# A change to a kernel

A Trainium2 kernel in raw Bass. Each change is traced through the code before it is run; then its result is given, and at the end why.

## The inputs

From the reference program:

~~~python
kernel_name = 'mk_conv_preact_d2_conv_nchw128_1a9ae1'
~~~

The reference program's inputs, by name, type and shape:

~~~text
x: float32 [16, 128, 64, 64]
L0_conv_g_pos: float32 [3, 128, 128, 3, 3]
L0_conv_g_neg: float32 [3, 128, 128, 3, 3]
L0_conv_bias: float32 [128]
L0_conv_input_factor: float32 []
L0_conv_output_factor: float32 []
L1_conv_Wq: float32 [64, 128]
L1_conv_Wk: float32 [64, 128]
L1_conv_Wv: float32 [64, 128]
L1_conv_B: float32 [64, 64]
L1_conv_Wm: float32 [128, 64]
~~~

## The kernel

This version passes the check below. Parts that the changes do not touch are left out, as marked.

~~~python
from contextlib import ExitStack
import concourse.bass as bass
from concourse import mybir
ALU = mybir.AluOpType
ACT = mybir.ActivationFunctionType
F32 = mybir.dt.float32
F16 = mybir.dt.float16
P = 128
B, H, W = 16, 64, 64
NP = 3
IC = 64
GROUP = 4
EPS = 1e-5
ROWS = 16
NG = H // ROWS
PX = ROWS * W
HALF = PX // 2
TP = ROWS // 2
PW = W + 2
STEPS = NG * NP
# ... lines 21 to 23 left out
ALPHA = 0.1 * C * C
KAPPA = 1023.0 / (LEVELS + ALPHA * LEVELS ** 3)
WSCALE = 64.0
STEP = 2.0 ** -8
ADC = C * 0.01 / STEP / (KAPPA * WSCALE)
CLIP = 16.0 / STEP
ROUND = 1.5 * 2.0 ** 23
ADC_SCALE = (2 * ADC, ADC, ADC)
ADC_ROUND = (2 * ROUND, ROUND, -ROUND)
ADC_CLIP = (2 * CLIP, CLIP, CLIP)
def conv_layers_kernel(nc, x, g_pos, g_neg, bias, in_factor, out_factor, Wq, Wk, Wv, Bm, Wm, out):
# ... lines 35 to 39 left out
    with ctx:
        def sb(name, shape, dt=F32):
            return ctx.enter_context(nc.sbuf_tensor(name, shape, dt))
        def sem(name):
            return ctx.enter_context(nc.semaphore(name))
        xs = [sb(f"xs{i}", [P, H * W]) for i in range(2)]
        x1 = sb("x1", [P, 2, H * W])
        fh = sb("fh", [P, H + 2, PW], F16)
        fl = sb("fl", [P, H + 2, PW], F16)
# ... lines 49 to 51 left out
        WH = sb("WH", [P, NP, 3, 4, P], F16)
        WL = sb("WL", [P, NP, 3, 4, P], F16)
        lv = [sb(f"lv{i}", [P, PX]) for i in range(2)]
# ... lines 55 to 71 left out
        zh = work("zh", F16, PX)
        zl = work("zl", F16, PX)
        ek = work("ek", F32, HALF)
# ... lines 75 to 86 left out
        rs = two("rs", [P, 1])
        sc1 = sb("sc1", [P, 1])
        bi1 = sb("bi1", [P, 1])
        bi2 = sb("bi2", [P, 1])
        wqkv = [sb(f"wqkv{i}", [P, 3 * IC], F16) for i in range(2)]
        eb2 = sb("eb2", [P, P])
        wmh = sb("wmh", [P, P], F16)
        wml = [sb(f"wml{i}", [P, P], F16) for i in range(2)]
# ... lines 95 to 100 stand in the diff
        outf = sb("outf", [P, 1])
        fin = sb("fin", [P, 1])
        CK = P * 9
        gp = x1[:, 0, 0:NP * CK]
# ... lines 105 to 113 stand in the diff
        loaded = [sem(f"loaded{g}") for g in range(NG)]
# ... lines 115 to 123 stand in the diff
        w_done = sem("w_done")
        zeroed = sem("zeroed")
        b_exp = sem("b_exp")
        small_turned = sem("small_turned")
        small_high = sem("small_high")
        small_done = sem("small_done")
        mid_ready = sem("mid_ready")
        m2_copied = sem("m2_copied")
# ... lines 132 to 137 stand in the diff
        biased = sem("biased")
        first_done = sem("first_done")
# ... lines 140 to 147 left out
        th_ready = sem("th_ready")
        tl_ready = sem("tl_ready")
        stats_in = [sem("stats_in0"), sem("stats_in1")]
# ... lines 151 to 155 left out
        gvar = [sem("gvar0"), sem("gvar1")]
        pool_step = [sem("pool_step0"), sem("pool_step1")]
        scale_made = sem("scale_made")
        scale_ready = sem("scale_ready")
        z_scale = sem("z_scale")
# ... lines 161 to 166 stand in the diff
        nd_ready = sem("nd_ready")
        rec_ready = sem("rec_ready")
# ... lines 169 to 175 left out
        def waits_apart(eng, *waits):
            values = [v if isinstance(v, int) else eng.to_reg(v) for _, v in waits]
# ... lines 178 to 183 stand in the diff
            eng.tensor_tensor(t[:, 0, rows, :], d[0], d[2], ALU.subtract)
# ... lines 185 to 203 stand in the diff
                cols = slice(g * PX, (g + 1) * PX)
                sp.dma_start(xs[parity][:, cols].rearrange("p (a n) -> p a n", a=1),
                             x_v[:, bass.ds(image, 1), cols]).then_inc(loaded[g], 16)
            def store(image, parity, k):
                sp.wait_ge(second_done, nth(image, NG, k))
                cols = slice(k * PX, (k + 1) * PX)
# ... lines 210 to 221 stand in the diff
            sp.dma_start(wqk_in[0:IC, :], Wq).then_inc(small_loaded, 16)
            sp.dma_start(wqk_in[IC:P, :], Wk).then_inc(small_loaded, 16)
            sp.dma_start(wv_in[0:IC, :], Wv).then_inc(small_loaded, 16)
            sp.wait_ge(zeroed, 1)
            sp.dma_start(bm_in[0:IC, 0:IC], Bm).then_inc(small_loaded, 16)
            sp.dma_start(bm_in[IC:P, IC:P], Bm).then_inc(small_loaded, 16)
# ... lines 228 to 240 stand in the diff
                        sp.wait_ge(first_done, nth(p, NG, g))
                        load(p + 2, parity, g)
                    if prev:
                        store(p - 1, 1 - parity, g)
            phases(sp, phase)
            for k in range(NG):
# ... lines 247 to 269 stand in the diff
                    wh, wl = WH[:, plane, y, j, :], WL[:, plane, y, j, :]
                    th, tl = TH[parity][:, j, rows, y:y + W], TL[parity][:, j, rows, y:y + W]
                    nc.tensor.matmul(out, wh, th, start=fresh and y == 0, stop=False,
                                     skip_group_check=True)
                    nc.tensor.matmul(out, wh, tl, start=False, stop=False, skip_group_check=True)
# ... lines 275 to 294 stand in the diff
                                 start=True, stop=True).then_inc(grouped[which], 1)
            def project(bank, cols, w):
                high, low = (t[:, cols * IC:(cols + 1) * IC] for t in wqkv)
                for m, (lhsT, rhs) in enumerate(((high, zh[w]), (low, zh[w]), (high, zl[w]))):
                    for h in range(2):
                        last = nc.tensor.matmul(bank[h * IC:(h + 1) * IC, :], lhsT,
                                                rhs[:, h * HALF:(h + 1) * HALF], start=m == 0,
                                                stop=m == 2, skip_group_check=True)
# ... lines 303 to 309 stand in the diff
                    pe.wait_ge(gvar[0], nth(image, 1, 0, -2))
                if w:
                    pe.wait_ge(rounded, STEPS * B)
                project(banks[w][0], 1, w)
                project(banks[w][1], 2, w).then_inc(kv_ready, 1)
            def numerator_denominator(image, k, w):
                pe.wait_ge(exp_ready, nth(image, NG, k))
                nc.tensor.matmul(banks[w][0], eb2[:, :], ek[w], start=True, stop=True)
                pe.wait_ge(ekv_ready, nth(image, NG, k))
                nc.tensor.matmul(banks[w][1], eb2[:, :], ekv[w], start=True, stop=True).then_inc(nd_ready, 1)
            def queries(image, k, w):
                pe.wait_ge(rec_ready, nth(image, NG, k))
                project(banks[w][0], 0, w).then_inc(q_ready, 1)
            def mix(image, k, w):
                pe.wait_ge(o_low, nth(image, NG, k))
                for h, src in ((0, sa[w]), (1, sbb[w])):
                    out = banks[w][1 - h]
# ... lines 327 to 373 stand in the diff
                b = q % 2
                if not (isinstance(image, int) and image == 0 and q < 2):
                    act.wait_ge(fl_ready, nth(image, NG, q - 2))
                    act.wait_ge(fh_ready, nth(image, NG, q - 2))
                nc.scalar.activation(lv[b][:, :], xs[parity][:, q * PX:(q + 1) * PX], ACT.Identity,
                                     bias=bi1[:, :], scale=sc1[:, :]).then_inc(leveled, 1)
            def cubic(image, q):
                b = q % 2
                act.wait_ge(quantised, nth(image, NG, q))
                nc.scalar.activation(lv[b][:, :], nn[:, :], ACT.Square).then_inc(squared, 1)
                act.wait_ge(squared, nth(image, NG, q))
                nc.scalar.activation(lv[b][:, :], lv[b][:, :], ACT.Identity, bias=KAPPA,
                                     scale=KAPPA * ALPHA).then_inc(cubed, 1)
# ... lines 387 to 391 left out
            def adc_round(p, n, first_image):
# ... lines 393 to 396 left out
                nc.scalar.activation(u[i][:, :, :].rearrange("p (t e) w -> p e t w", e=2),
                                     pairs[n % 3][:, :, :].rearrange("p e (t w) -> p e t w", w=W),
                                     ACT.Identity, bias=ADC_ROUND[i],
                                     scale=ADC_SCALE[i]).then_inc(rounded, 1)
# ... lines 401 to 403 left out
            def z_high(image, parity, k, w):
# ... lines 405 to 408 left out
                nc.scalar.activation(zh[w], x1[:, parity, k * PX:(k + 1) * PX], ACT.Identity,
                                     bias=bi2[:, :], scale=rs[1][:, :]).then_inc(zh_ready, 1)
            def exponent(image, k, w):
                act.wait_ge(kv_ready, nth(image, NG, k))
                nc.scalar.activation(ek[w], banks[w][0], ACT.Exp, scale=1.0 / WSCALE).then_inc(exp_ready, 1)
            def gated_high(image, k, w):
# ... lines 415 to 427 stand in the diff
                        add_bias(p, parity, n // NP)
                    if prev and cur and n in (3, 5, 7, 9):
                        z_high(p - 1, 1 - parity, (n - 3) // 2, 0)
                    if nxt and n >= 4 and n % 2 == 0:
                        level(p + 1, 1 - parity, (n - 4) // 2)
# ... lines 433 to 436 left out
                    if nxt and n >= 5 and n % 2 == 1:
                        cubic(p + 1, (n - 5) // 2)
                if not cur and prev:
                    for k in range(NG):
                        z_high(p - 1, 1 - parity, k, k)
                    for stage in (exponent, gated_high):
# ... lines 443 to 489 stand in the diff
                    c = 2 * g + h
                    last = nc.vector.bn_stats(st[:, c, :], src[:, c * HALF:(c + 1) * HALF])
                last.then_inc(stats_in[which], 1)
                if g == NG - 1:
                    waits_apart(dve, (stats_in[which], nth(image, NG, NG - 1)))
                    nc.vector.bn_aggr(mv[which][:, :], st[:, :, :].rearrange("p a b -> p (a b)")
                                      ).then_inc(aggregated[which], 1)
            def group_moments(which, image):
                dve.wait_ge(grouped[which], nth(image, 1, 0))
                nc.vector.bn_stats(gst[which][:, :], L[which][:, 0:GROUP]).then_inc(gstats[which], 1)
                waits_apart(dve, (gstats[which], nth(image, 1, 0)))
                nc.vector.bn_aggr(gmv[which][:, :], gst[which][:, :]).then_inc(gmean[which], 1)
                dve.wait_ge(gmean[which], nth(image, 1, 0))
                nc.vector.tensor_scalar(gv[which][:, :], L[which][:, GROUP:GROUP + 1], 1.0 / GROUP, gmv[which][:, 1:2],
                                        ALU.mult, ALU.add).then_inc(gvar[which], 1)
            def stats_x(image, parity, g):
                dve.wait_ge(loaded[g], nth(image, 16, 15))
                channel_stats(0, xs[parity], image, g)
            def quantise(image, q):
                b = q % 2
                dve.wait_ge(leveled, nth(image, NG, q))
                nc.vector.tensor_scalar(lv[b][:, :], lv[b][:, :], ROUND, ROUND - LEVELS, ALU.add, ALU.max
                                        ).then_inc(clip_lo, 1)
                dve.wait_ge(clip_lo, nth(image, NG, q))
                nc.vector.tensor_scalar(nn[:, :], lv[b][:, :], ROUND + LEVELS, ROUND, ALU.min, ALU.subtract
                                        ).then_inc(quantised, 1)
            def split_f(image, q):
# ... lines 517 to 523 left out
                rows = slice(1 + q * ROWS, 1 + (q + 1) * ROWS)
                nc.vector.tensor_scalar(fh[:, rows, 1:1 + W], lv[b][:, :].rearrange("p (r w) -> p r w", w=W),
                                        ROUND, ROUND, ALU.add, ALU.subtract).then_inc(fh_ready, 1)
            def rows_high(image, parity, g):
                dve.wait_ge(fh_ready, nth(image, NG, min(g + 1, NG - 1)))
                if not (isinstance(image, int) and image < 2):
                    dve.wait_ge(conv_ready, nth(image, STEPS, STEPS - 1, 2))
                winograd_rows(nc.vector, fh, TH[parity], g).then_inc(th_ready, 1)
            def mix_middle(p, n):
                pair, m = pairs[n % 3], m2
                dve.wait_ge(m2_copied, nth(p, STEPS, n))
# ... lines 535 to 548 stand in the diff
                                               op0=ALU.subtract, op1=ALU.add).then_inc(combined, 1)
                dve.wait_ge(combined, nth(p, NG, g))
                dve.wait_ge(biased, nth(p, NG, g))
                if g == 0 and not (isinstance(p, int) and p < 2):
# ... lines 553 to 564 left out
            def ratio(image, k, w):
                dve.wait_ge(nd_ready, nth(image, NG, k))
                nc.vector.reciprocal(rec[w], banks[w][0]).then_inc(rec_ready, 1)
                dve.wait_ge(rec_ready, nth(image, NG, k))
                nc.vector.tensor_tensor(rec[w], banks[w][1], rec[w], ALU.mult).then_inc(ratio_ready, 1)
# ... lines 570 to 579 left out
            def second_residual(image, parity, k, w):
                dve.wait_ge(mix_ready, nth(image, NG, k))
                for h in range(2):
                    xh = x1[:, parity, (2 * k + h) * HALF:(2 * k + h + 1) * HALF]
# ... lines 584 to 614 stand in the diff
                    if cur and n in (2, 3):
                        rows_high(p, parity, n)
                    if nxt and n in (5, 7, 9, 11):
                        quantise(p + 1, (n - 5) // 2)
                    if nxt and n in (6, 8, 10):
# ... lines 620 to 628 stand in the diff
                        ratio(p - 1, k, k)
                    for k in range(NG):
                        gate(p - 1, k, k)
                    for k in range(NG):
# ... lines 633 to 662 stand in the diff
                nc.gpsimd.tensor_copy(gin[which][:, GROUP:GROUP + 1], mv[which][:, 1:2]).then_inc(spread[which], 1)
            def inverse_std(which, image):
                s = pool_step[which]
                waits_apart(pool, (gvar[which], nth(image, 1, 0)))
                nc.gpsimd.tensor_scalar(rs[which][:, :], gv[which][:, :], EPS, None, ALU.add).then_inc(s, 1)
                pool.wait_ge(s, nth(image, 2, 0))
                nc.gpsimd.tensor_tensor(rs[which][:, :], rs[which][:, :], mhalf[:, :], ALU.pow).then_inc(s, 1)
            def scale_x(image):
# ... lines 671 to 678 left out
            def scale_z(image):
                inverse_std(1, image)
                waits_apart(pool, (pool_step[1], nth(image, 2, 1)))
                nc.gpsimd.tensor_scalar(bi2[:, :], gmv[1][:, 0:1], rs[1][:, :], -1.0, ALU.mult, ALU.mult
                                        ).then_inc(z_scale, 1)
# ... lines 684 to 696 stand in the diff
                                            ).then_inc(zl_ready, 1)
            def low_part(image, q):
                pool.wait_ge(fh_ready, nth(image, NG, q))
                rows = slice(1 + q * ROWS, 1 + (q + 1) * ROWS)
                if q == 0 and not (isinstance(image, int) and image == 0):
                    pool.wait_ge(tl_ready, nth(image, NG, NG - 1, 1))
                nc.gpsimd.tensor_tensor(fl[:, rows, 1:1 + W], lv[q % 2][:, :].rearrange("p (r w) -> p r w", w=W),
                                        fh[:, rows, 1:1 + W], ALU.subtract).then_inc(fl_ready, 1)
            def rows_low(image, parity, g):
                pool.wait_ge(fl_ready, nth(image, NG, min(g + 1, NG - 1)))
# ... lines 707 to 744 stand in the diff
_OUT = ((B, P, H, W), "float32")
# ... lines 746 to 761 left out
~~~

## The check

Each version is built for the chip and then run in the instruction-level simulator with its race detector on. The run must end, and the outputs must be finite and agree with the reference within bounds. A version can fail by a data race, a semaphore race, a deadlock, NaN or inf, wrong values, a read of memory that it has not written, or a refusal by the build. The simulator fills memory that was never written with NaN and refuses most reads of bytes that still belong to an earlier tile.

## Change 1, to the kernel above

~~~diff
--- before.py
+++ after.py
@@ -95,6 +95,7 @@
         ident = sb("ident", [P, P])
         gsum = sb("gsum", [P, P])
         mask = sb("mask", [P, GROUP])
+        mask_made = sem("mask_made")
         mhalf = sb("mhalf", [P, 1])
         bcol = sb("bcol", [P, 1])
         inf = sb("inf", [P, 1])
@@ -105,9 +106,8 @@
         gn = x1[:, 1, 0:NP * CK]
         ws = T[1][:, :, :, :, :].rearrange("p a b c d -> p (a b c d)")[:, 0:2 * 9 * 2 * P].bitcast(F32)
         ws = ws.rearrange("p (i y j c) -> p i y j c", i=NP, y=3, j=2)
-        wqk_in, wv_in, bm_in, wm_in = (u[0][:, :, :].rearrange("p r w -> p (r w)")[:, n * P:(n + 1) * P]
-                                       for n in range(4))
-        esum = lv[0][:, 0:3 * P].rearrange("p (y c) -> p y c", y=3)
+        wqk_in, wv_in, bm_in, wm_in = (x1[:, 1, NP * CK + n * P:NP * CK + (n + 1) * P] for n in range(4))
+        esum = ek[0][:, 0:3 * P].rearrange("p (y c) -> p y c", y=3)
         pairs = [ctx.enter_context(nc.psum_tensor(f"pair{i}", [P, 2, HALF], F32)) for i in range(3)]
         L = [ctx.enter_context(nc.psum_tensor(f"L{i}", [P, HALF], F32)) for i in range(2)]
         banks = [[t[:, :] for t in L]] + [[t[:, 0, :], t[:, 1, :]] for t in pairs]
@@ -115,9 +115,11 @@
         stored = [sem(f"stored{g}") for g in range(NG)]
         g_loaded = [sem(f"g_loaded{i}") for i in range(NP)]
         small_loaded = sem("small_loaded")
+        factors_loaded = sem("factors_loaded")
         pads_zero = sem("pads_zero")
         consts_made = sem("consts_made")
         const_step = sem("const_step")
+        w_diff = sem("w_diff")
         w_step = sem("w_step")
         w_turned = sem("w_turned")
         w_high = sem("w_high")
@@ -132,6 +134,7 @@
         mid_mixed = sem("mid_mixed")
         conv_ready = sem("conv_ready")
         rounded = sem("rounded")
+        clipped01 = sem("clipped01")
         clipped = sem("clipped")
         summed = sem("summed")
         combined = sem("combined")
@@ -161,6 +164,8 @@
         zf_ready = sem("zf_ready")
         zl_ready = sem("zl_ready")
         zh_ready = sem("zh_ready")
+        last_zf = sem("last_zf")
+        last_zl = sem("last_zl")
         kv_ready = sem("kv_ready")
         exp_ready = sem("exp_ready")
         ekv_ready = sem("ekv_ready")
@@ -178,6 +183,8 @@
             eng.wait_ge(consts_made, 1)
             for (s, _), v in zip(waits, values):
                 eng.wait_ge(s, v)
+        def turn_bank(n):
+            return pairs[n // 2][:, n % 2, :] if n < 6 else L[n % 2][:, :]
         def winograd_rows(eng, f, t, g):
             d = [f[:, g * ROWS + k:g * ROWS + k + ROWS - 1:2, :] for k in range(4)]
             rows = slice(g * TP, (g + 1) * TP)
@@ -185,19 +192,22 @@
             eng.tensor_tensor(t[:, 1, rows, :], d[1], d[2], ALU.add)
             eng.tensor_tensor(t[:, 2, rows, :], d[2], d[1], ALU.subtract)
             return eng.tensor_tensor(t[:, 3, rows, :], d[3], d[1], ALU.subtract)
+        def clip_plane(eng, n):
+            i = n % NP
+            return eng.tensor_scalar(u[i][:, :, :], u[i][:, :, :], ADC_ROUND[i] + ADC_CLIP[i],
+                                     ADC_ROUND[i] - ADC_CLIP[i], ALU.min, ALU.max)
         block = ctx.enter_context(nc.Block())
         def nth(image, per_image, m, back=0):
             return image * per_image + (m + 1 - back * per_image)
         def phases(eng, phase):
-            phase(-1, 1, False, False, True)
-            phase(0, 0, False, True, True)
-            phase(1, 1, True, True, True)
+            phase(0, 0, (False, False, True, True))
+            phase(1, 1, (False, True, True, True))
             with eng.Fori(2, B - 3, 2) as p:
-                phase(p, 0, True, True, True)
-                phase(p + 1, 1, True, True, True)
-            phase(B - 2, 0, True, True, True)
-            phase(B - 1, 1, True, True, False)
-            phase(B, 0, True, False, False)
+                phase(p, 0, (True, True, True, True))
+                phase(p + 1, 1, (True, True, True, True))
+            phase(B - 2, 0, (True, True, True, True))
+            phase(B - 1, 1, (True, True, True, False))
+            phase(B, 0, (True, True, False, False))
         @block.sync
         def _(sp):
             def load(image, parity, g):
@@ -210,12 +220,11 @@
                 sp.dma_start(out_v[:, bass.ds(image, 1), cols],
                              x1[:, parity, cols].rearrange("p (a n) -> p a n", a=1)
                              ).then_inc(stored[k], 16)
-            load(0, 0, 0)
-            for g in range(1, NG):
+            for g in range(NG):
                 load(0, 0, g)
-            sp.dma_start(bcol[:, :], bias.rearrange("(c a) -> c a", a=1)).then_inc(small_loaded, 16)
-            sp.dma_start(inf[:, :], in_factor.partition_broadcast(P)).then_inc(small_loaded, 16)
-            sp.dma_start(outf[:, :], out_factor.partition_broadcast(P)).then_inc(small_loaded, 16)
+            sp.dma_start(inf[:, :], in_factor.partition_broadcast(P)).then_inc(factors_loaded, 16)
+            sp.dma_start(bcol[:, :], bias.rearrange("(c a) -> c a", a=1)).then_inc(factors_loaded, 16)
+            sp.dma_start(outf[:, :], out_factor.partition_broadcast(P)).then_inc(factors_loaded, 16)
             for i in range(NP):
                 sp.dma_start(gp[:, i * CK:(i + 1) * CK], gp_v[:, i, :]).then_inc(g_loaded[i], 16)
                 sp.dma_start(gn[:, i * CK:(i + 1) * CK], gn_v[:, i, :]).then_inc(g_loaded[i], 16)
@@ -228,13 +237,15 @@
             sp.dma_start(wm_in[:, 0:IC], Wm).then_inc(small_loaded, 16)
             sp.dma_start(wm_in[:, IC:P], Wm).then_inc(small_loaded, 16)
             for g in range(NG - 1):
+                sp.wait_ge(stats_in[0], g + 1)
                 load(1, 1, g)
-            def phase(p, parity, prev, cur, nxt):
-                if not cur and not prev:
-                    return
+            def phase(p, parity, images):
+                prev2, prev, cur, nxt = images
                 if nxt:
                     if prev:
                         sp.wait_ge(first_done, nth(p - 1, NG, NG - 1))
+                    else:
+                        sp.wait_ge(stats_in[0], NG)
                     load(p + 1, 1 - parity, NG - 1)
                 for g in range(NG):
                     if nxt and g < NG - 1 and not (isinstance(p, int) and p + 2 >= B):
@@ -247,23 +258,25 @@
                 sp.wait_ge(stored[k], 16 * B)
         @block.tensor
         def _(pe):
-            pe.wait_ge(consts_made, 1)
-            for i in range(NP):
+            def turn_plane(i):
+                pe.wait_ge(w_step, 4 * (i + 1))
+                if i == NP - 1:
+                    pe.wait_ge(gvar[0], 1)
                 for y in range(3):
                     n = i * 3 + y
-                    pe.wait_ge(w_step, 5 * (i + 1))
-                    bank = pairs[n // 2 % 3][:, n % 2, :]
-                    if n >= 6:
-                        pe.wait_ge(w_done, n - 5)
+                    if n == 8:
+                        pe.wait_ge(w_done, 7)
                     d = gp[:, i * CK:(i + 1) * CK].rearrange("p (c y x) -> p y x c", y=3, x=3)
                     for j, src in enumerate((d[:, y, 0], ws[:, i, y, 0], ws[:, i, y, 1], d[:, y, 2])):
-                        last = nc.tensor.transpose(bank[:, j * P:(j + 1) * P], src, ident[:, :])
+                        last = nc.tensor.transpose(turn_bank(n)[:, j * P:(j + 1) * P], src, ident[:, :])
                     last.then_inc(w_turned, 1)
-            pe.wait_ge(small_loaded, 16 * 10)
-            nc.tensor.transpose(L[0][:, 0:P], wqk_in, ident[:, :])
-            nc.tensor.transpose(L[0][:, P:P + IC], wv_in[0:IC, :], ident[0:IC, 0:IC])
-            nc.tensor.transpose(L[1][:, 0:P], bm_in, ident[:, :])
-            nc.tensor.transpose(L[1][:, P:2 * P], wm_in, ident[:, :]).then_inc(small_turned, 1)
+            def turn_small():
+                pe.wait_ge(small_loaded, 16 * 7)
+                pe.wait_ge(w_done, 9)
+                nc.tensor.transpose(L[0][:, 0:P], wqk_in, ident[:, :])
+                nc.tensor.transpose(L[0][:, P:P + IC], wv_in[0:IC, :], ident[0:IC, 0:IC])
+                nc.tensor.transpose(L[1][:, 0:P], bm_in, ident[:, :])
+                nc.tensor.transpose(L[1][:, P:2 * P], wm_in, ident[:, :]).then_inc(small_turned, 1)
             def taps(out, plane, parity, g, j, fresh):
                 rows = slice(g * TP, (g + 1) * TP)
                 for y in range(3):
@@ -275,20 +288,26 @@
                     last = nc.tensor.matmul(out, wl, th, start=False, stop=y == 2,
                                             skip_group_check=True)
                 return last
-            def middle(p, parity, n, first_image):
+            def middle(p, parity, n, j, first_image):
                 g, i = divmod(n, NP)
-                if i == 0:
-                    pe.wait_ge(th_ready, nth(p, NG, g))
-                    pe.wait_ge(tl_ready, nth(p, NG, g))
-                if not first_image or n >= 3:
-                    pe.wait_ge(rounded, nth(p, STEPS, n - 3))
-                taps(pairs[n % 3][:, 0, :], i, parity, g, 1, True)
-                taps(pairs[n % 3][:, 1, :], i, parity, g, 2, True).then_inc(mid_ready, 1)
-            def outer(p, parity, n):
+                if j == 1:
+                    if i == 0:
+                        pe.wait_ge(th_ready, nth(p, NG, g))
+                        pe.wait_ge(tl_ready, nth(p, NG, g))
+                    if first_image and g == 0:
+                        pe.wait_ge(w_done, 3 * (i + 1))
+                    else:
+                        pe.wait_ge(rounded, nth(p, STEPS, n - 3))
+                last = taps(pairs[n % 3][:, j - 1, :], i, parity, g, j, True)
+                if j == 2:
+                    last.then_inc(mid_ready, 1)
+            def outer(p, parity, n, j):
                 g, i = divmod(n, NP)
-                pe.wait_ge(mid_mixed, nth(p, STEPS, n))
-                taps(pairs[n % 3][:, 0, :], i, parity, g, 0, False)
-                taps(pairs[n % 3][:, 1, :], i, parity, g, 3, False).then_inc(conv_ready, 1)
+                if j == 0:
+                    pe.wait_ge(mid_mixed, nth(p, STEPS, n))
+                last = taps(pairs[n % 3][:, j // 3, :], i, parity, g, j, False)
+                if j == 3:
+                    last.then_inc(conv_ready, 1)
             def group_stats(which, image):
                 pe.wait_ge(spread[which], nth(image, 1, 0))
                 nc.tensor.matmul(L[which][:, 0:GROUP + 1], gsum[:, :], gin[which][:, :],
@@ -303,7 +322,12 @@
                 return last
             def keys_values(image, k, w, nxt):
                 pe.wait_ge(zh_ready, nth(image, NG, k))
-                pe.wait_ge(zl_ready, nth(image, 2 * NG, 2 * k + 1))
+                if isinstance(image, int) and image == B - 1 and k % 2 == 0:
+                    pe.wait_ge(last_zl, k // 2 + 1)
+                elif isinstance(image, int) and image == B - 1:
+                    pe.wait_ge(zl_ready, nth(image, 2 * NG, k))
+                else:
+                    pe.wait_ge(zl_ready, nth(image, 2 * NG, 2 * k + 1))
                 if k and not w:
                     pe.wait_ge(second_done, nth(image, NG, k - 1))
                 if k == 0 and nxt:
@@ -327,47 +351,65 @@
                     nc.tensor.matmul(out, wmh[:, :], src, start=True, stop=False)
                     last = nc.tensor.matmul(out, wml[h][:, :], src, start=False, stop=True)
                 last.then_inc(mix_ready, 1)
-            def phase(p, parity, prev, cur, nxt):
+            def phase(p, parity, images):
+                prev2, prev, cur, nxt = images
                 first_image = isinstance(p, int) and p == 0
-                if first_image:
-                    pe.wait_ge(w_done, 9)
-                    pe.wait_ge(small_done, 1)
                 for n in range(STEPS):
                     k, late = divmod(n - LAYER2, 2)
                     second = prev and cur and n >= LAYER2
+                    if n == 0:
+                        have, o = prev, (p - 1, 1 - parity, STEPS - 1)
+                    else:
+                        have, o = cur, (p, parity, n - 1)
                     if cur:
-                        middle(p, parity, n, first_image)
-                    if second:
-                        queries(p - 1, k, 0) if late else keys_values(p - 1, k, 0, nxt)
-                    if n == 0 and prev:
-                        outer(p - 1, 1 - parity, STEPS - 1)
-                    elif n > 0 and cur:
-                        outer(p, parity, n - 1)
-                    if prev and n == 2:
-                        group_stats(1, p - 1)
+                        middle(p, parity, n, 1, first_image)
+                    if prev2 and n == 0:
+                        mix(p - 2, NG - 1, 0)
+                    if second and not late and k:
+                        mix(p - 1, k - 1, 0)
+                    if cur:
+                        middle(p, parity, n, 2, first_image)
+                    if first_image and n == 0:
+                        turn_plane(NP - 1)
                     if nxt and n == 3:
                         group_stats(0, p + 1)
                     if second:
-                        mix(p - 1, k, 0) if late else numerator_denominator(p - 1, k, 0)
-                if not cur and prev:
+                        queries(p - 1, k, 0) if late else keys_values(p - 1, k, 0, nxt)
+                    if have:
+                        outer(*o, 0)
+                    if prev and n == 2:
+                        group_stats(1, p - 1)
+                    if have:
+                        outer(*o, 3)
+                    if first_image and n == 1:
+                        turn_small()
+                    if second and not late:
+                        numerator_denominator(p - 1, k, 0)
+                if not cur:
                     for stage in (lambda i, k, w: keys_values(i, k, w, False), numerator_denominator, queries, mix):
                         for k in range(NG):
                             stage(p - 1, k, k)
+            pe.wait_ge(consts_made, 1)
+            group_stats(0, 0)
+            for i in range(NP - 1):
+                turn_plane(i)
             phases(pe, phase)
         @block.scalar
         def _(act):
-            for n in range(9):
-                act.wait_ge(w_turned, n + 1)
-                i, y = divmod(n, 3)
-                nc.scalar.activation(WH[:, i, y, :, :].rearrange("p j o -> p (j o)"), pairs[n // 2 % 3][:, n % 2, :],
-                                     ACT.Identity, scale=WSCALE).then_inc(w_high, 1)
-            act.wait_ge(small_turned, 1)
-            nc.scalar.activation(wqkv[0][:, :], L[0][:, 0:3 * IC], ACT.Identity, scale=WSCALE)
-            nc.scalar.activation(wmh[:, :], L[1][:, P:2 * P], ACT.Identity, scale=WSCALE).then_inc(small_high, 1)
-            act.wait_ge(zeroed, 2)
-            for h in range(2):
-                d = slice(h * IC, (h + 1) * IC)
-                nc.scalar.activation(eb2[d, d], L[1][d, d], ACT.Exp).then_inc(b_exp, 1)
+            def high_weights(i):
+                for y in range(3):
+                    n = 3 * i + y
+                    act.wait_ge(w_turned, n + 1)
+                    nc.scalar.activation(WH[:, i, y, :, :].rearrange("p j o -> p (j o)"), turn_bank(n),
+                                         ACT.Identity, scale=WSCALE).then_inc(w_high, 1)
+            def small_weights():
+                act.wait_ge(small_turned, 1)
+                nc.scalar.activation(wqkv[0][:, :], L[0][:, 0:3 * IC], ACT.Identity, scale=WSCALE)
+                nc.scalar.activation(wmh[:, :], L[1][:, P:2 * P], ACT.Identity, scale=WSCALE).then_inc(small_high, 1)
+                act.wait_ge(zeroed, 2)
+                for h in range(2):
+                    d = slice(h * IC, (h + 1) * IC)
+                    nc.scalar.activation(eb2[d, d], L[1][d, d], ACT.Exp).then_inc(b_exp, 1)
             def level(image, parity, q):
                 if q == 0:
                     act.wait_ge(scale_ready, nth(image, 1, 0))
@@ -415,13 +457,18 @@
                 act.wait_ge(o_ready, nth(image, NG, k))
                 nc.scalar.copy(sa[w][0:IC, :], rec[w][0:IC, :])
                 nc.scalar.copy(sbb[w][IC:P, :], rec[w][IC:P, :]).then_inc(o_high, 1)
-            def phase(p, parity, prev, cur, nxt):
+            def phase(p, parity, images):
+                prev2, prev, cur, nxt = images
                 first_image = isinstance(p, int) and p == 0
                 for n in range(STEPS):
                     k, late = divmod(n - LAYER2, 2)
                     second = prev and cur and n >= LAYER2
                     if cur:
                         copy_m2(p, n, first_image)
+                    if first_image and n == 0:
+                        high_weights(NP - 1)
+                    if first_image and n == 1:
+                        small_weights()
                     if second:
                         gated_high(p - 1, k, 0) if late else exponent(p - 1, k, 0)
                     if cur and n % NP == 2:
@@ -443,47 +490,49 @@
                         for k in range(NG):
                             stage(p - 1, k, k)
             act.wait_ge(consts_made, 1)
+            level(0, 0, 0)
+            level(0, 0, 1)
+            cubic(0, 0)
+            high_weights(0)
+            cubic(0, 1)
+            high_weights(1)
+            for q in range(2, NG):
+                level(0, 0, q)
+                cubic(0, q)
             phases(act, phase)
         @block.vector
         def _(dve):
-            nc.vector.memset(bm_in, 0.0).then_inc(zeroed, 1)
-            nc.vector.memset(eb2[:, :], 0.0).then_inc(zeroed, 1)
-            for h in range(2):
-                nc.vector.memset(wml[h][:, :], 0.0).then_inc(zeroed, 1)
-            for t in (fh, fl):
-                nc.vector.memset(t[:, :, :], 0.0).then_inc(pads_zero, 1)
-            for i in range(NP):
-                dve.wait_ge(g_loaded[i], 32)
-                gi = gp[:, i * CK:(i + 1) * CK]
-                d = gi.rearrange("p (c y x) -> p y x c", y=3, x=3)
-                nc.vector.tensor_tensor(gi, gi, gn[:, i * CK:(i + 1) * CK], ALU.subtract).then_inc(w_step, 1)
-                dve.wait_ge(w_step, 5 * i + 1)
+            def sum_weights(i):
+                dve.wait_ge(w_diff, i + 1)
+                d = gp[:, i * CK:(i + 1) * CK].rearrange("p (c y x) -> p y x c", y=3, x=3)
                 nc.vector.tensor_tensor(esum, d[:, :, 0, :], d[:, :, 2, :], ALU.add).then_inc(w_step, 1)
-                dve.wait_ge(w_step, 5 * i + 2)
+                dve.wait_ge(w_step, 4 * i + 1)
                 nc.vector.tensor_scalar(esum, esum, 0.5, None, ALU.mult).then_inc(w_step, 1)
-                dve.wait_ge(w_step, 5 * i + 3)
+                dve.wait_ge(w_step, 4 * i + 2)
                 for j in range(2):
                     nc.vector.scalar_tensor_tensor(out=ws[:, i, :, j, :], in0=d[:, :, 1, :], scalar=0.5 - j, in1=esum,
                                                    op0=ALU.mult, op1=ALU.add).then_inc(w_step, 1)
-                dve.wait_ge(w_step, 5 * i + 5)
-            for n in range(3 * NP):
-                i, y = divmod(n, 3)
-                dve.wait_ge(w_high, n + 1)
-                nc.vector.scalar_tensor_tensor(out=WL[:, i, y, :, :].rearrange("p j o -> p (j o)"),
-                                               in0=pairs[n // 2 % 3][:, n % 2, :], scalar=WSCALE,
-                                               in1=WH[:, i, y, :, :].rearrange("p j o -> p (j o)"),
-                                               op0=ALU.mult, op1=ALU.subtract).then_inc(w_done, 1)
-            dve.wait_ge(b_exp, 2)
-            dve.wait_ge(small_high, 1)
-            nc.vector.tensor_scalar(fin[:, :], outf[:, :], 2.0 * STEP, None, ALU.mult)
-            nc.vector.scalar_tensor_tensor(out=wqkv[1][:, :], in0=L[0][:, 0:3 * IC], scalar=WSCALE,
-                                           in1=wqkv[0][:, :], op0=ALU.mult, op1=ALU.subtract)
-            dve.wait_ge(zeroed, 4)
-            for h in range(2):
-                rows = slice(h * IC, (h + 1) * IC)
-                last = nc.vector.scalar_tensor_tensor(out=wml[h][rows, :], in0=L[1][rows, P:2 * P], scalar=WSCALE,
-                                                      in1=wmh[rows, :], op0=ALU.mult, op1=ALU.subtract)
-            last.then_inc(small_done, 1)
+                dve.wait_ge(w_step, 4 * i + 4)
+            def low_weights(i):
+                for y in range(3):
+                    n = 3 * i + y
+                    dve.wait_ge(w_high, n + 1)
+                    nc.vector.scalar_tensor_tensor(out=WL[:, i, y, :, :].rearrange("p j o -> p (j o)"),
+                                                   in0=turn_bank(n), scalar=WSCALE,
+                                                   in1=WH[:, i, y, :, :].rearrange("p j o -> p (j o)"),
+                                                   op0=ALU.mult, op1=ALU.subtract).then_inc(w_done, 1)
+            def small_low():
+                dve.wait_ge(b_exp, 2)
+                dve.wait_ge(small_high, 1)
+                nc.vector.tensor_scalar(fin[:, :], outf[:, :], 2.0 * STEP, None, ALU.mult)
+                nc.vector.scalar_tensor_tensor(out=wqkv[1][:, :], in0=L[0][:, 0:3 * IC], scalar=WSCALE,
+                                               in1=wqkv[0][:, :], op0=ALU.mult, op1=ALU.subtract)
+                dve.wait_ge(zeroed, 4)
+                for h in range(2):
+                    rows = slice(h * IC, (h + 1) * IC)
+                    last = nc.vector.scalar_tensor_tensor(out=wml[h][rows, :], in0=L[1][rows, P:2 * P], scalar=WSCALE,
+                                                          in1=wmh[rows, :], op0=ALU.mult, op1=ALU.subtract)
+                last.then_inc(small_done, 1)
             def channel_stats(which, src, image, g):
                 st = st12[which]
                 for h in range(2):
@@ -535,14 +584,13 @@
                 nc.vector.tensor_tensor(pair[:, 1, :], pair[:, 0, :], m[:, :], ALU.subtract)
                 nc.vector.tensor_tensor(pair[:, 0, :], pair[:, 0, :], m[:, :], ALU.add).then_inc(mid_mixed, 1)
             def clip(p, n):
-                i = n % NP
                 dve.wait_ge(rounded, nth(p, STEPS, n))
-                nc.vector.tensor_scalar(u[i][:, :, :], u[i][:, :, :], ADC_ROUND[i] - ADC_CLIP[i],
-                                        ADC_ROUND[i] + ADC_CLIP[i], ALU.max, ALU.min).then_inc(clipped, 1)
+                clip_plane(nc.vector, n).then_inc(clipped, 1)
             def finish_group(p, parity, g):
                 uu = [t[:, :, :].rearrange("p r w -> p (r w)") for t in u]
                 cols = slice(g * PX, (g + 1) * PX)
-                dve.wait_ge(clipped, nth(p, STEPS, NP * g + 2))
+                dve.wait_ge(clipped, nth(p, NG, g))
+                dve.wait_ge(clipped01, nth(p, 2 * NG, 2 * g + 1))
                 nc.vector.tensor_tensor(uu[1], uu[1], uu[2], ALU.add).then_inc(summed, 1)
                 dve.wait_ge(summed, nth(p, NG, g))
                 nc.vector.scalar_tensor_tensor(out=uu[1], in0=uu[0], scalar=ADC_ROUND[0], in1=uu[1],
@@ -584,31 +632,52 @@
                     last = nc.vector.scalar_tensor_tensor(out=xh, in0=banks[w][1 - h], scalar=1.0 / WSCALE,
                                                           in1=xh, op0=ALU.mult, op1=ALU.add)
                 last.then_inc(second_done, 1)
-            def phase(p, parity, prev, cur, nxt):
+            def last_z_low(image, parity, k):
+                dve.wait_ge(z_scale, nth(image, 1, 0))
+                nc.vector.tensor_scalar(lv[k // 2][:, :], x1[:, parity, k * PX:(k + 1) * PX], rs[1][:, :], bi2[:, :],
+                                        ALU.mult, ALU.add).then_inc(last_zf, 1)
+                dve.wait_ge(last_zf, k // 2 + 1)
+                dve.wait_ge(zh_ready, nth(image, NG, k))
+                nc.vector.tensor_tensor(zl[k], lv[k // 2][:, :], zh[k], ALU.subtract).then_inc(last_zl, 1)
+            def phase(p, parity, images):
+                prev2, prev, cur, nxt = images
+                p_is_first = isinstance(p, int) and p == 0
                 for n in range(STEPS):
                     k, late = divmod(n - LAYER2, 2)
                     second = prev and cur and n >= LAYER2
                     m, image, mpar = (n - 2, p, parity) if n >= 2 else (n - 2 + STEPS, p - 1, 1 - parity)
                     have = cur if n >= 2 else prev
                     whole = have and m % NP == NP - 1
+                    if prev2 and n == 0:
+                        second_residual(p - 2, parity, NG - 1, 0)
+                    if second and not late and k:
+                        second_residual(p - 1, 1 - parity, k - 1, 0)
                     if cur:
                         mix_middle(p, n)
                     if second:
                         gate(p - 1, k, 0) if late else weighted_values(p - 1, k, 0)
-                    if prev and n == 3:
-                        group_moments(1, p - 1)
-                    if nxt and n < NG:
-                        stats_x(p + 1, 1 - parity, n)
-                    if have:
+                    if whole:
                         clip(image, m)
                     if second and late:
                         gated_low(p - 1, k, 0)
                     if whole:
                         finish_group(image, mpar, m // NP)
-                    if second:
-                        second_residual(p - 1, 1 - parity, k, 0) if late else ratio(p - 1, k, 0)
+                    if second and not late:
+                        ratio(p - 1, k, 0)
                     if whole:
                         stats_x1(image, mpar, m // NP)
+                    if nxt and n < NG - 1:
+                        stats_x(p + 1, 1 - parity, n)
+                    if nxt and n == 2:
+                        stats_x(p + 1, 1 - parity, NG - 1)
+                    if prev and n == 2:
+                        group_moments(1, p - 1)
+                    if nxt and n == 3:
+                        group_moments(0, p + 1)
+                    if p_is_first and n == 0:
+                        low_weights(NP - 1)
+                    if p_is_first and n == 1:
+                        small_low()
                     if cur and n == 0:
                         split_f(p, 3)
                         rows_high(p, parity, 1)
@@ -620,9 +689,9 @@
                         split_f(p + 1, (n - 6) // 2)
                     if nxt and n == 9:
                         rows_high(p + 1, 1 - parity, 0)
-                    if nxt and n == 3:
-                        group_moments(0, p + 1)
-                if not cur and prev:
+                if not cur:
+                    for k in (0, 2):
+                        last_z_low(p - 1, 1 - parity, k)
                     for k in range(NG):
                         weighted_values(p - 1, k, k)
                     for k in range(NG):
@@ -633,30 +702,61 @@
                         gated_low(p - 1, k, k)
                     for k in range(NG):
                         second_residual(p - 1, 1 - parity, k, k)
+            nc.vector.memset(bm_in, 0.0).then_inc(zeroed, 1)
+            nc.vector.memset(eb2[:, :], 0.0).then_inc(zeroed, 1)
+            for h in range(2):
+                nc.vector.memset(wml[h][:, :], 0.0).then_inc(zeroed, 1)
+            for t in (fh, fl):
+                for r in (0, H + 1):
+                    nc.vector.memset(t[:, r, :], 0.0)
+                for c in (0, W + 1):
+                    last = nc.vector.memset(t[:, 1:H + 1, c:c + 1], 0.0)
+                last.then_inc(pads_zero, 1)
+            dve.wait_ge(const_step, 2)
+            nc.vector.tensor_reduce(mask[:, :], ident[:, :].rearrange("p (b j) -> p j b", j=GROUP),
+                                    mybir.AxisListType.X, ALU.add).then_inc(mask_made, 1)
+            for g in range(NG):
+                stats_x(0, 0, g)
+            group_moments(0, 0)
+            quantise(0, 0)
+            sum_weights(0)
+            split_f(0, 0)
+            quantise(0, 1)
+            low_weights(0)
+            split_f(0, 1)
+            sum_weights(1)
+            rows_high(0, 0, 0)
+            low_weights(1)
+            sum_weights(2)
+            quantise(0, 2)
+            split_f(0, 2)
+            quantise(0, 3)
             phases(dve, phase)
         @block.gpsimd
         def _(pool):
             c = const_step
             nc.gpsimd.memset(ident[:, :], 0.0).then_inc(c, 1)
-            nc.gpsimd.memset(gsum[:, :], 0.0).then_inc(c, 1)
-            nc.gpsimd.memset(mask[:, :], 0.0).then_inc(c, 1)
-            nc.gpsimd.memset(mhalf[:, :], -0.5).then_inc(c, 1)
-            pool.wait_ge(c, 4)
+            pool.wait_ge(c, 1)
             nc.gpsimd.affine_select(out=ident[:, :], in_=ident[:, :], compare_op=ALU.not_equal, fill=1.0,
                                     base=0, pattern=[[-1, P]], channel_multiplier=1).then_inc(c, 1)
+            nc.gpsimd.memset(mhalf[:, :], -0.5)
+            nc.gpsimd.memset(gsum[:, :], 1.0).then_inc(c, 1)
+            gs = gsum[:, :].rearrange("p (b j) -> p b j", j=GROUP)
+            pool.wait_ge(c, 3)
+            nc.gpsimd.affine_select(out=gs, in_=gs, compare_op=ALU.is_ge, fill=0.0, base=0,
+                                    pattern=[[-GROUP, P // GROUP], [0, GROUP]], channel_multiplier=1).then_inc(c, 1)
+            pool.wait_ge(c, 4)
+            nc.gpsimd.affine_select(out=gs, in_=gs, compare_op=ALU.is_ge, fill=0.0, base=GROUP - 1,
+                                    pattern=[[GROUP, P // GROUP], [0, GROUP]], channel_multiplier=-1).then_inc(c, 1)
             pool.wait_ge(c, 5)
-            iv = ident[:, :].rearrange("p (b j) -> p b j", j=GROUP)
-            gs = gsum[:, :].rearrange("p (b j) -> p b j", j=GROUP)
-            for j in range(GROUP):
-                for k in range(GROUP):
-                    nc.gpsimd.tensor_tensor(gs[:, :, j], gs[:, :, j], iv[:, :, k], ALU.add).then_inc(c, 1)
-                    pool.wait_ge(c, 6 + GROUP * j + k)
-            for k in range(P // GROUP):
-                nc.gpsimd.tensor_tensor(mask[:, :], mask[:, :], iv[:, k, :], ALU.add).then_inc(c, 1)
-                pool.wait_ge(c, 22 + k)
-            pool.wait_ge(small_loaded, 16 * 10)
+            pool.wait_ge(mask_made, 1)
+            pool.wait_ge(factors_loaded, 16 * 3)
             nc.gpsimd.tensor_scalar(inf[:, :], inf[:, :], LEVELS, None, ALU.mult).then_inc(consts_made, 1)
             pool.wait_ge(consts_made, 1)
+            def weight_difference(i):
+                pool.wait_ge(g_loaded[i], 32)
+                gi = gp[:, i * CK:(i + 1) * CK]
+                nc.gpsimd.tensor_tensor(gi, gi, gn[:, i * CK:(i + 1) * CK], ALU.subtract).then_inc(w_diff, 1)
             def spread_stats(which, image):
                 waits_apart(pool, (aggregated[which], nth(image, 1, 0)))
                 nc.gpsimd.tensor_scalar(gin[which][:, 0:GROUP], mask[:, :], mv[which][:, 0:1], None, ALU.mult)
@@ -684,13 +784,14 @@
             def z_low(image, parity, k, w):
                 for h in range(2):
                     c = 2 * k + h
-                    if c == 0:
+                    done = c if w == 0 else 2 * (k // 2) + h
+                    if done == 0:
                         waits_apart(pool, (z_scale, nth(image, 1, 0)))
                     else:
-                        waits_apart(pool, (zl_ready, nth(image, 2 * NG, c - 1)))
+                        waits_apart(pool, (zl_ready, nth(image, 2 * NG, done - 1)))
                     nc.gpsimd.tensor_scalar(zf[:, :], x1[:, parity, c * HALF:(c + 1) * HALF], rs[1][:, :],
                                             bi2[:, :], ALU.mult, ALU.add).then_inc(zf_ready, 1)
-                    pool.wait_ge(zf_ready, nth(image, 2 * NG, c))
+                    pool.wait_ge(zf_ready, nth(image, 2 * NG, done))
                     pool.wait_ge(zh_ready, nth(image, NG, k))
                     cols = slice(h * HALF, (h + 1) * HALF)
                     nc.gpsimd.tensor_tensor(zl[w][:, cols], zf[:, :], zh[w][:, cols], ALU.subtract
@@ -707,38 +808,72 @@
                 if not (isinstance(image, int) and image < 2):
                     pool.wait_ge(conv_ready, nth(image, STEPS, STEPS - 1, 2))
                 winograd_rows(nc.gpsimd, fl, TL[parity], g).then_inc(tl_ready, 1)
-            def phase(p, parity, prev, cur, nxt):
+            def phase(p, parity, images):
+                prev2, prev, cur, nxt = images
                 second = prev and cur
+                def clip(image, n):
+                    waits_apart(pool, (rounded, nth(image, STEPS, n)))
+                    clip_plane(nc.gpsimd, n).then_inc(clipped01, 1)
+                if prev:
+                    clip(p - 1, STEPS - 2)
                 if cur:
                     low_part(p, 3)
                 if prev:
                     spread_stats(1, p - 1)
                 if cur:
                     rows_low(p, parity, 2)
+                    clip(p, 0)
                 if nxt:
                     spread_stats(0, p + 1)
                 if prev:
                     scale_z(p - 1)
                 if second:
                     z_low(p - 1, 1 - parity, 0, 0)
+                if cur:
+                    clip(p, 1)
                 if nxt:
                     scale_x(p + 1)
                 if cur:
                     rows_low(p, parity, 3)
-                for q in range(1, NG):
-                    if second:
-                        z_low(p - 1, 1 - parity, q, 0)
-                    if nxt and q == NG - 1:
-                        rows_low(p + 1, 1 - parity, 0)
-                    if nxt:
-                        low_part(p + 1, q - 1)
+                if second:
+                    z_low(p - 1, 1 - parity, 1, 0)
+                if cur:
+                    clip(p, 3)
+                if nxt:
+                    low_part(p + 1, 0)
+                if cur:
+                    clip(p, 4)
+                if second:
+                    z_low(p - 1, 1 - parity, 2, 0)
+                if nxt:
+                    low_part(p + 1, 1)
+                if cur:
+                    clip(p, 6)
+                if second:
+                    z_low(p - 1, 1 - parity, 3, 0)
+                if cur:
+                    clip(p, 7)
+                if nxt:
+                    rows_low(p + 1, 1 - parity, 0)
+                    low_part(p + 1, 2)
+                if cur:
+                    clip(p, 9)
                 if nxt:
                     rows_low(p + 1, 1 - parity, 1)
-                if prev and not cur:
-                    for k in range(NG):
+                if not cur:
+                    for k in (1, 3):
                         z_low(p - 1, 1 - parity, k, k)
-            pool.wait_ge(small_done, 1)
+            spread_stats(0, 0)
+            scale_x(0)
+            weight_difference(0)
+            weight_difference(1)
             pool.wait_ge(pads_zero, 2)
+            low_part(0, 0)
+            weight_difference(2)
+            low_part(0, 1)
+            rows_low(0, 0, 0)
+            low_part(0, 2)
+            rows_low(0, 0, 1)
             phases(pool, phase)
 _INS = ["x", "L0_conv_g_pos", "L0_conv_g_neg", "L0_conv_bias", "L0_conv_input_factor", "L0_conv_output_factor",
         "L1_conv_Wq", "L1_conv_Wk", "L1_conv_Wv", "L1_conv_B", "L1_conv_Wm"]
~~~

### Trace

1. Hunks in order.
- Buffers: among them the new semaphore `mask_made`. `wqk_in, wv_in, bm_in, wm_in` move from `u[0]` to `x1[:, 1]`, and `esum` moves from `lv[0]` to `ek[0]`.
- Semaphores: `factors_loaded`, `w_diff`, `clipped01`, `last_zf`, `last_zl`.
- Helpers `turn_bank` and `clip_plane`; `phases` loses phase -1 and passes four flags.
- SP: factor loads regrouped; image 1 loads gated on `stats_in[0]`.
- PE: weight turns split, planes 0 and 1 up front; `mix` moved one step later; `middle` and `outer` halved.
- ACT and DVE: image 0 levelling moves to the prologue; small weights at n=1; pad memsets only on borders; `last_z_low`.
- Pool: constants by `affine_select`; weight differences; two clips of three.

2. Spaces. CK=1152 and NP*CK=3456, so four slices of 128 end at 3968, within 4096 and disjoint from `gn` (0 to 3456). `esum` takes 384 of the 512 floats of `ek[0]`. `bm_in` is memset before SP passes `zeroed` 1. `wv_in` is turned only on rows 0:IC, which the DMA writes. `small_loaded` gets 7 DMAs, and PE waits for 112.

3. Constants. `const_step` runs: ident memset 1, select 2, gsum memset 3, selects 4 and 5. DVE waits for 2 and reduces ident over b, so `mask[p,j]` is 1 where p%4==j, as before. The selects keep gsum where p-4b>=0 and 3-p+4b>=0, that is p//4==b, equal to the old sum. `consts_made` follows `const_step` 5, `mask_made` and `factors_loaded` 48, so PE, ACT and DVE see bcol, inf and outf through it.

4. Does the prologue deadlock? DVE: `stats_x` x4, then `group_moments(0, 0)`, which needs PE `group_stats`, which needs pool `spread_stats`; each is first in its queue. ACT levels 0 and 1, then `cubic(0, 0)` needs `quantise(0, 0)`. `sum_weights(0)` needs `w_diff` 1, issued on pool after `scale_x(0)`. PE plane 0 needs `w_step` 4, ACT `high_weights(0)` then `w_high` 3, and DVE `low_weights(0)` follows. `cubic(0, 1)` comes after `high_weights(0)`, and `split_f(0, 1)` sits after `low_weights(0)`. `weight_difference(2)` precedes `low_part(0, 1)`, and DVE `sum_weights(2)` comes later. `level(0, 0, 2)` needs `fl_ready` 1, from `low_part(0, 0)`. No cycle.

5. Turn banks. n=0..5 use the six pair banks; n=6, 7, 8 use L0, L1, L0. Plane 2 waits for `gvar[0]` 1, so L0 has been read by `group_moments`; n=8 waits for `w_done` 7, which frees L0. `middle` at n=0, 1, 2 waits for `w_done` 3, 6, 9. Pair 0 held n=0,1, pair 1 n=2,3, pair 2 n=4,5: each is released by the wait, and plane i is complete. PE turns plane 2 after `middle(0)`, ACT copies it after `copy_m2(0)`, DVE lowers it after `mix_middle(0, 0)`: compatible orders.

6. Small weights. `turn_small` waits for `w_done` 9, then writes L0 and L1. The next L0 writer is `group_stats(0, 1)` at n=3. It needs `spread[0]`, which follows DVE `stats_x` at n=2, after `small_low` at n=1. PE no longer waits for `small_done`, yet `wqkv[1]` is read only in phase 1, after later DVE `mid_mixed` waits, so it is ordered.

7. Does a scratch buffer get overwritten early? `gp` is in `x1[:, 0]`, first overwritten by `finish_group(0, 0)` at n=4. DVE has by then waited for `w_high` 9, which ACT gives after `w_turned` 9. `ws` in `T[1]` is rewritten from DVE n=9. The inputs in `x1[:, 1]` are read before `small_turned`, a phase before image 1 writes there.

8. Pads. Rows 0 and 65, columns 0 and 65 of rows 1..64 are zeroed; `split_f` and `low_part` fill 1..64 by 1..64. Rows before use: `rows_low(0, 0, 0)` reads rows 0..17, and `fl_ready` 2 covers 1..32. Pool waits for `pads_zero` 2; DVE waits on its own later `fh_ready`.

9. Clips. Pool issues n=10 of the previous image, then 0, 1, 3, 4, 6, 7, 9: eight per image in order. `finish_group` waits `clipped01` at 8p+2g+2: for g=3 that is 9 and 10, and 10 leads the next phase's pool list, while DVE needs it at n=1. For g=0 DVE waits at n=4; pool `clip(p, 1)` follows `z_low(p-1, 0)`, which needs `zh_ready` from ACT n=3 and `gvar[1]` from DVE n=2. For g=1 (DVE n=7) pool needs `split_f(p+1, 0)` at DVE n=6. For g=2 (n=10) it needs the split at n=8 and ACT's z at n=9. No cycle. `clipped` now has four per image, matching `nth(p, NG, g)`. What `adc_round` waits for is left out.

10. Deferred `mix`. PE n=6 issues `mix(p-1, 0)`, DVE n=6 the residual first, then `keys_values(1)` waits `second_done`. The last one runs at n=0 of the next phase, L banks next written at n=2 by `group_stats(1, ...)`, which needs DVE n=1. `second_residual(p-2, parity, 3)` has the right parity. SP holds `store(p-1, .., 3)` until DVE reaches phase p+1 n=0; the `load` of group 3 behind it is needed at n=2. The flags give prev2 false at phase 1 and true at 2 and B, so each third mix is done once.

11. Drain. DVE takes k=0, 2 into `lv[0]`, `lv[1]`; pool takes k=1, 3 with done 0,1 then 2,3. PE waits `last_zl` 1 and 2 for even k, `zl_ready` image*8+2 and +4 for odd: both match. `lv` was last read by `low_part(B-1, 3)`, earlier on pool than `z_scale`, with a `fl_ready` wait between in `rows_low`. The rows of `zl[k]` are written after `zh_ready`, as pool did. Where the drain's extra `work` slots live is left out; nothing printed puts them in `lv`.

12. Loads of image 1 on `loaded[g]` come after `stats_in[0]` g+1, so two DMAs never share an unfinished count. `waits_apart` makes one register value per pool clip in the loop; its release is the builder's matter and not printed.

13. No fault is found. The riskiest new access is the pool clip of `u[0]` and `u[1]` beside DVE and ACT, closed by `dve.wait_ge(clipped01, nth(p, 2 * NG, 2 * g + 1))`. The remaining doubt lies in unseen waits and pool registers. The forecast is a pass.

Verdict before the run: it passes the check (chance of passing: 75 in 100).

### Result

The version passed the check.

## Why change 1 passed

A near version failed with a semaphore race:

~~~text
SemaphoreRace: SP (I-73) increments semaphore 101:loaded0 from 16 to 32 and is not ordered after DVE (I-4955)'s wait for it >= 16, which can be met by SP (I-52) (incremented it to 16) and also by this update: on hardware the wait may pass after either.
~~~

From that version to this one:

~~~diff
--- before.py
+++ after.py
@@ -238,4 +238,5 @@
             sp.dma_start(wm_in[:, IC:P], Wm).then_inc(small_loaded, 16)
             for g in range(NG - 1):
+                sp.wait_ge(stats_in[0], g + 1)
                 load(1, 1, g)
             def phase(p, parity, images):
@@ -244,4 +245,6 @@
                     if prev:
                         sp.wait_ge(first_done, nth(p - 1, NG, NG - 1))
+                    else:
+                        sp.wait_ge(stats_in[0], NG)
                     load(p + 1, 1 - parity, NG - 1)
                 for g in range(NG):
@@ -632,9 +635,9 @@
             def last_z_low(image, parity, k):
                 dve.wait_ge(z_scale, nth(image, 1, 0))
-                nc.vector.tensor_scalar(lv[0][:, :], x1[:, parity, k * PX:(k + 1) * PX], rs[1][:, :], bi2[:, :],
+                nc.vector.tensor_scalar(lv[k // 2][:, :], x1[:, parity, k * PX:(k + 1) * PX], rs[1][:, :], bi2[:, :],
                                         ALU.mult, ALU.add).then_inc(last_zf, 1)
                 dve.wait_ge(last_zf, k // 2 + 1)
                 dve.wait_ge(zh_ready, nth(image, NG, k))
-                nc.vector.tensor_tensor(zl[k], lv[0][:, :], zh[k], ALU.subtract).then_inc(last_zl, 1)
+                nc.vector.tensor_tensor(zl[k], lv[k // 2][:, :], zh[k], ALU.subtract).then_inc(last_zl, 1)
             def phase(p, parity, images):
                 prev2, prev, cur, nxt = images
~~~

The easiest place to break was `loaded[g]`. Image 0 and image 1 both add 16 to it, and `stats_x` waits with `dve.wait_ge(loaded[g], nth(image, 16, 15))`, which is 16 for image 0. The new DVE prologue runs `stats_x(0, 0, g)` early, with no earlier wait on any SP load. SP must therefore hold image 1 back.

It does so with `sp.wait_ge(stats_in[0], g + 1)` before `load(1, 1, g)`, and with `sp.wait_ge(stats_in[0], NG)` before group 3. `stats_in[0]` is raised after the `bn_stats` that follow the wait, so the wait is over before SP adds the second 16.

The near version lacked both lines. Its message names SP (I-73) raising `loaded0` from 16 to 32, unordered after DVE (I-4955)'s wait for 16. The rule comes from the message: the wait may be met by either update. The DMA skill page gives the same hazard: with two DMAs in flight on one semaphore, early completions of the second can fill the count.

The old kernel also issued `load(1, 1, g)` ungated. Why that passed is not shown. Its `stats_x` came after waits behind `small_loaded`, whose ten loads are queued after image 0's.

The near diff also split `lv[0]` into `lv[k // 2]`, so the second `last_z_low` no longer writes the buffer that the first one's subtraction reads, with no wait for that subtraction between them. Failure from that alone was not run.

The trace in hindsight. Step 12 decided the case: image 1's loads come after `stats_in[0]` g+1, so "two DMAs never share an unfinished count". It gives the protecting line but not how the missing wait would show as a semaphore race, and step 13 ranked the pool clip as riskiest instead.

Step 11 states that k=0, 2 use `lv[0]` and `lv[1]`, without testing whether two buffers are needed.

Steps 9, 10 and 11 leaned on left-out lines: the waits of `adc_round`, the value of `LAYER2`, and the drain's extra `work` slots. Step 12 left open the pool registers of `waits_apart`. The pass settles these for the simulator and the build; it settles nothing about the chip.

To carry over. When a consumer's wait moves earlier in a prologue, check that every later DMA raising the same semaphore is ordered after that wait, by a signal the consumer gives after it, or after the increments that the wait counts.
